# A change to a kernel

A Trainium2 kernel in raw Bass for eight cores. Each change is traced through the code before it is run; then its result is given, and at the end why.

## The inputs

From the reference program:

~~~python
kernel_name = 'mk_seq_preln_d2_jaxref_1024_8afe0c'
~~~

The reference program's inputs, by name, type and shape, before any split over the cores:

~~~text
L0_attn_x: float32 [8, 2048, 1024]
L0_attn_W_DQ: float32 [512, 64]
L0_attn_W_UQ: float32 [64, 512]
L0_attn_W_DKV: float32 [1024, 64]
L0_attn_W_UKV: float32 [128, 1024]
L0_attn_W_QR: float32 [64, 64]
L0_attn_W_KR: float32 [64, 64]
L0_attn_W_O: float32 [64, 64]
L0_attn_q_norm_w: float32 [64]
L0_attn_k_norm_w: float32 [64]
L0_ffn_weight: float32 [1024, 1024]
L1_attn_W_dq: float32 [256, 1024]
L1_attn_W_uq: float32 [1024, 256]
L1_attn_W_dkv: float32 [256, 1024]
L1_attn_W_uk: float32 [1024, 256]
L1_attn_W_uv: float32 [1024, 256]
L1_attn_W_o: float32 [1024, 1024]
L1_ffn_W1: float32 [1024, 4096]
L1_ffn_b1: float32 [4096]
L1_ffn_quantum_phases: float32 [4096]
L1_ffn_quantum_weights_real: float32 [4096]
L1_ffn_quantum_weights_imag: float32 [4096]
L1_ffn_W2: float32 [4096, 1024]
L1_ffn_b2: float32 [1024]
~~~

## The kernel

This version passes the check below. Parts that the changes do not touch are left out, as marked.

~~~python
import math
import numpy as np
import concourse.bass as bass
import concourse.mybir as mybir
from concourse.bass_utils import run_bass_kernel_spmd
F32 = mybir.dt.float32
BF16 = mybir.dt.bfloat16
AF = mybir.ActivationFunctionType
OP = mybir.AluOpType
AX = mybir.AxisListType
T = 2048
D = 1024
NCH = 8
NQ = 4
QW = 512
NKC = 16
HD = 64
RMS_EPS = 1.1920929e-07
LN_EPS = 1e-5
DFF = 4096
# ... lines 21 to 26 stand in the diff
SBANK = (0, 1, 4, 5)
PBANK = (2, 3, 7)
class Sig:
    def __init__(self, nc, name, counted, known):
        self.sem = nc.semaphore(name).__enter__()
        self.name, self.counted, self.known, self.n = name, counted, known, 0
    def up(self, *step):
        self.n += 1
        self.counted[(self.name, *step)] = self.n
        return self.sem, 1
    def up16(self, *step):
        self.n += 16
        self.counted[(self.name, *step)] = self.n
        return self.sem, 16
    def at(self, *step):
        return self.sem, self.known[(self.name, *step)] if self.known else 1
def blocks():
    return [(h, qq, kc) for h in range(16) for qq in range(NQ) for kc in range(4 * qq + 4)]
# ... lines 45 to 51 left out
class Kernel:
    def __init__(self, known):
        self.nc = bass.Bass("TRN2", target_bir_lowering=False)
        self.counted = {}
# ... lines 56 to 58 left out
    def sig(self, name):
        return Sig(self.nc, name, self.counted, self.known)
    def declare_dram(self):
        self.dr = {}
        for name, shape, dt in (
# ... lines 64 to 69 left out
                ("wuv1", [D, 256], F32), ("wo1T", [D, D], F32), ("w1p", [DFF, D], F32),
                ("w2", [DFF, D], F32), ("b1", [32, 128], F32), ("th1", [32, 128], F32),
                ("qwr", [32, 128], F32), ("qwi", [32, 128], F32), ("b2", [8, 128], F32),
                ("ident", [128, 128], F32), ("mask", [128, 4 * QW], BF16),
                ("identb", [128, 128], BF16), ("all1", [128, 128], F32),
                ("one1", [1, 128], F32), ("ones2b", [128, 2], F32), ("onesb2", [2, 128], F32)):
            self.dr[name] = self.nc.dram_tensor(name, shape, dt, kind="ExternalInput").ap()
        self.y_out = self.nc.dram_tensor("y_out", [T, D], F32, kind="ExternalOutput").ap()
    def sb(self, name, shape, dt=F32):
        return self.nc.alloc_sbuf_tensor(name, list(shape), dt)
    def ov(self, name, shape, dt, off):
# ... lines 81 to 87 stand in the diff
        self.I128 = self.sb("I128", [128, 128])
        self.ALL1 = self.sb("ALL1", [128, 128])
        self.ONES2B = self.sb("ONES2B", [128, 2])
        self.ONESB2 = self.sb("ONESB2", [2, 128])
        self.ONE1 = self.sb("ONE1", [1, 128])
        self.SM = self.sb("SM", [128, 64])
        self.ROWS = self.sb("ROWS", [2, QW])
        self.SC = [self.sb(f"SC_{i}", [128, QW]) for i in range(4)]
        self.RBF = self.sb("RBF", [128, QW])
        self.TMPE = self.sb("TMPE", [128, QW])
        self.I128B = self.sb("I128B", [128, 128], BF16)
        self.VEC = self.sb("VECL", [128, 192])
        self.TR32 = self.sb("TR32", [32, 128])
        self.base = self.nc.sbuf_top - 104 * K
        self.PS = [self.nc.alloc_psum_tensor(f"PS{i}", [128, QW], F32) for i in range(8)]
# ... lines 103 to 145 left out
        self.CKV = [self.ov(f"CKV{i}", [128, T], F32, i * 8 * K) for i in range(2)]
        self.UU = [self.ov(f"UU{i}", [128, T], F32, 16 * K + i * 8 * K) for i in range(2)]
        self.WA = [self.ov(f"L1W{i}", [128, T], F32, 48 * K + i * 8 * K) for i in range(2)]
        self.WUQT = self.ov("WUQT", [128, T], F32, 94 * K)
        self.QP = self.ov("QP", [128, T], F32, 48 * K)
        self.KHD = self.ov("KHD", [128, T], F32, 56 * K)
        self.VFA1 = self.ov("VFA1", [128, T], F32, 64 * K)
        self.VFB1 = self.ov("VFB1", [128, T], F32, 72 * K)
        self.XNH = self.ov("XNH", [128, 8 * QW], BF16, 0)
# ... lines 155 to 165 stand in the diff
        self.const_ld = self.sig("const_ld")
        self.w0a_ld = self.sig("w0a_ld")
        self.diag_ld = self.sig("diag_ld")
        self.wpa_ld, self.wpb_ld = self.sig("wpa_ld"), self.sig("wpb_ld")
        self.wtr_ld = [self.sig(f"wtr_ld{i}") for i in range(2)]
# ... lines 171 to 179 stand in the diff
        for i in range(16):
            e.dma_start(out=self.TM[i][:], in_=self.dr["x_in"][128 * i:128 * (i + 1), :]).then_inc(*self.x_ld[i].up16("x"))
        e.dma_start(out=self.I128[:, :], in_=self.dr["ident"][:, :]).then_inc(*self.ident_ld.up16("i"))
        for nm, dst in (("mask", self.MSK), ("all1", self.ALL1), ("one1", self.ONE1), ("ones2b", self.ONES2B),
                        ("onesb2", self.ONESB2), ("identb", self.I128B)):
            e.dma_start(out=dst[:, :], in_=self.dr[nm][:, :]).then_inc(*self.const_ld.up16("all"))
    def pe_entry(self, e):
        e.wait_ge(*self.ident_ld.at("i"))
        for c in range(NCH):
            for g in range(4):
# ... lines 190 to 192 left out
                for j in range(4):
                    tt = 4 * g + j
                    if c == 0:
                        e.wait_ge(*self.x_ld[tt].at("x"))
# ... lines 197 to 199 left out
    def dve_entry(self, e):
        for c in range(NCH):
            for g in range(4):
                n = 4 * c + g
                e.wait_ge(*self.pe.at("xT", n))
                e.tensor_copy(self.X[c][:, QW * g:QW * (g + 1)], self.PS[g % 2][:]).then_inc(*self.dve.up("x", n))
    def pe_ln(self, e, ln, qq):
        cols = slice(QW * qq, QW * (qq + 1))
        if qq:
            e.wait_ge(*self.act.at("ln_m2", ln, qq - 1))
        for c in range(NCH):
            e.matmul(self.PS[4][:], self.ALL1[:], self.X[c][:, cols], start=(c == 0), stop=(c == 7)).then_inc(*self.pe.up("ln_s", ln, qq, c))
            e.wait_ge(*self.act.at("ln_sq", ln, qq, c))
            e.matmul(self.PS[5][:], self.ALL1[:], self.SC[c % 2][:], start=(c == 0), stop=(c == 7)).then_inc(*self.pe.up("ln_q", ln, qq, c))
    def act_ln(self, e, ln, qq):
        cols = slice(QW * qq, QW * (qq + 1))
        for c in range(NCH):
# ... lines 217 to 220 left out
            e.activation(self.SC[c % 2][:], self.X[c][:, cols], AF.Square).then_inc(*self.act.up("ln_sq", ln, qq, c))
        e.wait_ge(*self.pe.at("ln_q", ln, qq, 7))
        e.activation(self.MU[:, cols], self.PS[4][:], AF.Identity, scale=1.0 / D).then_inc(*self.act.up("mu", ln, qq))
        if qq:
            e.wait_ge(*self.act.at("rb", ln, qq - 1))
        e.activation(self.SC[2][:], self.PS[5][:], AF.Identity, scale=1.0 / D).then_inc(*self.act.up("ln_m2", ln, qq))
        e.wait_ge(*self.act.at("mu", ln, qq))
        e.activation(self.SC[3][:], self.MU[:, cols], AF.Square).then_inc(*self.act.up("ln_mu2", ln, qq))
# ... lines 229 to 231 left out
        e.activation(self.RBC[:, cols], self.SC[3][:], AF.Exp, scale=-0.5).then_inc(*self.act.up("rb", ln, qq))
    def dve_ln(self, e, ln, qq):
        e.wait_ge(*self.act.at("ln_mu2", ln, qq))
        e.tensor_tensor(self.SC[2][:], self.SC[2][:], self.SC[3][:], OP.subtract).then_inc(*self.dve.up("ln_sub", ln, qq))
        e.wait_ge(*self.dve.at("ln_sub", ln, qq))
        e.tensor_single_scalar(self.SC[2][:], self.SC[2][:], LN_EPS, OP.add).then_inc(*self.dve.up("ln_var", ln, qq))
    def pe_head(self, e, L, h, kt, qt, vt, rows):
        half = h % 2
        hs_ctx, hs_z = (HI, LO) if half else (LO, HI)
        for qq in range(NQ):
# ... lines 242 to 244 left out
            for kc in range(kcmax + 2):
                if kc < kcmax:
# ... lines 247 to 255 left out
                    mm.then_inc(*self.pe.up("S", L, n))
# ... lines 257 to 268 left out
    def pe_ctx(self, e, L, w):
# ... lines 270 to 273 left out
        e.matmul(self.PS[6][hs_ctx, :], self.I128[hs_z, hs_z], self.RBF[hs_z, :], start=True, stop=True).then_inc(*self.pe.up("rzT", L, w))
    def act_head(self, e, L, h, col):
# ... lines 276 to 279 left out
        for qq in range(NQ):
            kcmax = 4 * qq + 4
            w = 4 * h + qq
            for kc in range(kcmax):
# ... lines 284 to 286 left out
                e.wait_ge(*self.pe.at("S", L, n))
                e.activation(self.E32[kc % 3][:], self.PS[SBANK[n % 4]][:], AF.Exp, bias=negc).then_inc(*self.act.up("exp", L, n))
# ... lines 289 to 291 left out
            e.activation(self.TMPE[hs_z, :], self.PS[PBANK[w % 3]][hs_z, :], AF.Ln).then_inc(*self.act.up("lnz", L, w))
            e.wait_ge(*self.act.at("lnz", L, w))
            e.activation(self.RBF[hs_z, :], self.TMPE[hs_z, :], AF.Exp, scale=-1.0).then_inc(*self.act.up("rz", L, w))
# ... lines 295 to 300 left out
    def dve_ctx(self, e, L, w):
        h, qq = w // 4, w % 4
# ... lines 303 to 305 left out
        e.tensor_copy(self.RBF[hs, :], self.PS[6][hs, :]).then_inc(*self.dve.up("rzc", L, w))
        e.wait_ge(*self.dve.at("rzc", L, w))
        e.tensor_tensor(self.TMPE[hs, :], self.PS[PBANK[w % 3]][hs, :], self.RBF[hs, :], OP.mult).then_inc(*self.dve.up("ctx", L, w))
        e.wait_ge(*self.dve.at("ctx", L, w))
        e.tensor_tensor(x, x, self.TMPE[hs, :], OP.add).then_inc(*self.dve.up("xadd", L, w))
    def dve_bound(self, e, L, h, qt, kt, col):
        e.tensor_reduce(self.SC[0][:, 0:1], qt[:, 0:T], AX.X, OP.max, apply_absolute_value=True).then_inc(*self.dve.up("bq", L, h))
        e.tensor_reduce(self.SC[0][:, 1:2], kt[:, 0:T], AX.X, OP.max, apply_absolute_value=True).then_inc(*self.dve.up("bk", L, h))
        e.wait_ge(*self.act.at("bnorm", L, h))
        e.tensor_tensor(self.SC[0][:, 6:7], self.SC[0][:, 4:5], self.SC[0][:, 5:6], OP.mult).then_inc(*self.dve.up("bprod", L, h))
        e.wait_ge(*self.dve.at("bprod", L, h))
        e.tensor_scalar(self.SM[:, col:col + 1], self.SC[0][:, 6:7], 43.0, -1.0, OP.min, OP.mult).then_inc(*self.dve.up("negc", L, h))
# ... lines 318 to 325 left out
    def sp_l0a(self, e):
        for nm, dst, cols in (("wdq", self.W_DQ, 64), ("wuqT", self.W_UQ, 64), ("wdkv", self.W_DKV, 64), ("wukvT", self.W_UKV, 128)):
            for ch in range(self.dr[nm].shape[0] // 128):
                e.dma_start(out=dst[:, cols * ch:cols * (ch + 1)], in_=self.dr[nm][128 * ch:128 * (ch + 1), :]).then_inc(*self.w0a_ld.up16("all"))
        for hs in (LO, HI):
            for nm, dst in (("wqrT", self.W_QR), ("wkrT", self.W_KR), ("woT", self.W_O)):
                e.dma_start(out=dst[hs, :], in_=self.dr[nm][:, :]).then_inc(*self.w0a_ld.up16("all"))
            for nm, col in (("qnw", 0), ("knw", 1)):
                e.dma_start(out=self.SM[hs, col:col + 1], in_=self.dr[nm][0:1, :]).then_inc(*self.w0a_ld.up16("all"))
        e.wait_ge(*self.dve.at("diag"))
        for tn, c0 in ((self.EQT, 0), (self.EKT, 64), (self.WOE2, 128)):
            e.dma_start(out=tn[64:128, 64:128], in_=self.STG[:, c0:c0 + 64]).then_inc(*self.diag_ld.up16("all"))
# ... lines 338 to 360 left out
        for tn, c0 in ((self.EQT, 0), (self.EKT, 64), (self.WOE2, 128)):
# ... lines 362 to 459 left out
    def dve_l0a(self, e, c):
        if c:
            e.wait_ge(*self.pe.at("PV", 0, 80 * c - 1))
        for i in range(11):
# ... lines 464 to 473 left out
                    e.tensor_copy(self.VFB[:, 128 * kc + 64:128 * (kc + 1)], self.PS[2 + kc % 2][:, 64:128]).then_inc(*self.dve.up("V", c, kc))
# ... lines 475 to 480 left out
            if 2 <= i <= 9:
# ... lines 482 to 484 left out
                rb = self.RSBP[k % 2]
# ... lines 486 to 573 left out
        for tt in range(16):
# ... lines 575 to 588 left out
        for qq in range(NQ):
# ... lines 590 to 614 left out
            e.tensor_copy(self.AT[m][:], self.PS[2][0:128, 0:256]).then_inc(*self.dve.up("at", m))
# ... lines 616 to 650 left out
        for tt in range(16):
# ... lines 652 to 675 left out
        for qq in range(NQ):
# ... lines 677 to 709 left out
    def pool_l0f(self, e):
        e.wait_ge(*self.pe.at("vef", 1, 1))
        e.wait_ge(*self.act.at("rb", 1, 3))
        for tt in range(16):
# ... lines 714 to 721 left out
        for qq in range(NQ):
            cols = slice(QW * qq, QW * (qq + 1))
            e.wait_ge(*self.dve.at("rab", qq))
            for cp in range(0, NCH, 2):
# ... lines 726 to 731 left out
                for j in range(2):
                    d = self.XN[:, QW * j:QW * (j + 1)]
                    e.tensor_tensor(d, self.X[cp + j][:, cols], self.MU[:, cols], OP.subtract).then_inc(*self.pool.up("qs", qq, cp, j))
                    e.wait_ge(*self.pool.at("qs", qq, cp, j))
                    e.tensor_tensor(d, d, self.RBC[:, cols], OP.mult).then_inc(*self.pool.up("qn", qq, cp, j))
# ... lines 737 to 741 left out
            for m in range(NCH):
                e.wait_ge(*self.dve.at("ff0", qq, m))
                e.tensor_tensor(self.X[m][:, cols], self.X[m][:, cols], self.SC[2 + m % 2][:], OP.add).then_inc(*self.pool.up("ff0", qq, m))
    def act_l0f(self, e):
        e.wait_ge(*self.dve.at("sm30"))
        for qq in range(NQ):
            for cp in range(0, NCH, 2):
# ... lines 749 to 753 left out
                e.activation(self.U[:], self.XN[:], AF.Identity, bias=self.SM[:, 30:31], scale=1.0).then_inc(*self.act.up("u", qq, cp))
                e.wait_ge(*self.act.at("u", qq, cp))
                e.activation(self.R[:], self.U[:], AF.Copy).then_inc(*self.act.up("r", qq, cp))
    def sp_l1a(self, e):
        e.wait_ge(*self.act.at("rb", 2, 3))
        e.wait_ge(*self.pool.at("ff0", 3, 7))
        for nm, dst in (("wdq1T", self.WA[0]), ("wdkv1T", self.WA[1])):
            for ch in range(8):
                e.dma_start(out=dst[:, 256 * ch:256 * (ch + 1)], in_=self.dr[nm][128 * ch:128 * (ch + 1), :]).then_inc(*self.w1a_ld.up16("down"))
        for ch in range(2):
            e.dma_start(out=self.WUQT[:, 1024 * ch:1024 * (ch + 1)], in_=self.dr["wuq1T"][128 * ch:128 * (ch + 1), :]).then_inc(*self.w1b_ld.up16("up"))
        for k, (nm, nch) in enumerate((("b1", 32), ("b2", 8), ("qwr", 32), ("th1", 32), ("qwi", 32))):
            if k:
                e.wait_ge(*self.pe.at("vecT", k - 1))
            e.dma_start(out=self.TR32[0:nch, :], in_=self.dr[nm][0:nch, :]).then_inc(*self.tr_ld.up16(k))
    def pe_l1a_down(self, e):
        e.wait_ge(*self.w1a_ld.at("down"))
        for qq in range(NQ):
            if qq:
                e.wait_ge(*self.dve.at("lat", qq - 1))
            for c in range(NCH):
                e.wait_ge(*self.dve.at("xn1", qq, c))
# ... lines 776 to 779 left out
    def dve_l1a_down(self, e):
        for qq in range(NQ):
            cols = slice(QW * qq, QW * (qq + 1))
            for c in range(NCH):
# ... lines 784 to 787 left out
                e.tensor_tensor(self.SC[0][:], self.X[c][:, cols], self.MU[:, cols], OP.subtract).then_inc(*self.dve.up("xs1", qq, c))
                e.wait_ge(*self.dve.at("xs1", qq, c))
                e.tensor_tensor(self.SC[0][:], self.SC[0][:], self.RBC[:, cols], OP.mult).then_inc(*self.dve.up("xn1", qq, c))
# ... lines 791 to 802 left out
    def pe_l1a(self, e, c):
# ... lines 804 to 808 left out
        if c == 2:
            for k, (c0, nch) in enumerate(((64, 32), (96, 8), (104, 32), (0, 32), (32, 32))):
# ... lines 811 to 813 left out
                e.transpose(self.PS[7][0:128, 0:nch], self.TR32[0:nch, :], self.I128[0:nch, 0:nch]).then_inc(*self.pe.up("vecT", k))
        for qq in range(NQ):
# ... lines 816 to 818 left out
        for qq in range(NQ):
# ... lines 820 to 823 left out
        for kc in range(NKC):
# ... lines 825 to 840 left out
        for qq in range(NQ):
            e.wait_ge(*self.pe.at("q1", c, qq))
            e.tensor_copy(self.QP[:, QW * qq:QW * (qq + 1)], self.PS[2 + qq][:]).then_inc(*self.dve.up("q1", c, qq))
        for qq in range(NQ):
            e.wait_ge(*self.pe.at("k1", c, qq))
            e.tensor_copy(self.KHD[:, QW * qq:QW * (qq + 1)], self.PS[2 + qq][:]).then_inc(*self.dve.up("k1", c, qq))
        for kc in range(NKC):
# ... lines 848 to 862 left out
    def dve_l1f_prologue(self, e):
        V, S = self.VEC, self.SC[1]
        for k, (c0, nch) in enumerate(((64, 32), (96, 8), (104, 32), (0, 32), (32, 32))):
            e.wait_ge(*self.pe.at("vecT", k))
            e.tensor_copy(V[:, c0:c0 + nch], self.PS[7][0:128, 0:nch]).then_inc(*self.dve.up("vec", k))
        e.wait_ge(*self.dve.at("vec", 4))
        e.tensor_copy(S[:, 96:128], V[:, 0:32]).then_inc(*self.dve.up("tsin"))
        e.wait_ge(*self.dve.at("tsin"))
        e.tensor_copy(V[:, 136:168], S[:, 96:128]).then_inc(*self.dve.up("ts2"))
# ... lines 872 to 874 left out
        e.tensor_scalar(V[:, 136:168], S[:, 96:128], 1.0, PI_F / 2.0, OP.mult, OP.add).then_inc(*self.dve.up("ts3"))
        e.wait_ge(*self.dve.at("ts3"))
        self.dve_rred(e, 136, "cos")
        e.wait_ge(*self.act.at("cos"))
        e.tensor_tensor(self.SC[2][:, 32:64], self.SC[2][:, 0:32], V[:, 32:64], OP.mult)
        e.tensor_tensor(self.SC[3][:, 32:64], self.SC[3][:, 0:32], V[:, 104:136], OP.mult).then_inc(*self.dve.up("ph_a"))
        e.wait_ge(*self.dve.at("ph_a"))
        e.tensor_tensor(self.SC[2][:, 32:64], self.SC[2][:, 32:64], self.SC[3][:, 32:64], OP.add).then_inc(*self.dve.up("ph_b"))
        e.wait_ge(*self.dve.at("ph_b"))
        e.scalar_tensor_tensor(V[:, 32:64], self.SC[2][:, 32:64], 0.1, V[:, 32:64], OP.mult, OP.mult)
# ... lines 885 to 902 stand in the diff
        e.scalar_tensor_tensor(V[:, c0:c0 + 32], S[:, 64:96], -TPI_LO, V[:, c0:c0 + 32], OP.mult, OP.add).then_inc(*self.dve.up(nm, "lo"))
        e.wait_ge(*self.dve.at(nm, "lo"))
    def act_l1f_prologue(self, e):
        e.wait_ge(*self.dve.at("sin", "lo"))
        e.activation(self.SC[2][:, 0:32], self.VEC[:, 136:168], AF.Sin).then_inc(*self.act.up("sin"))
        e.wait_ge(*self.dve.at("cos", "lo"))
        e.activation(self.SC[3][:, 0:32], self.VEC[:, 136:168], AF.Sin).then_inc(*self.act.up("cos"))
# ... lines 910 to 1113 stand in the diff
        e.wait_ge(*self.dve.at("x", 31))
        for qq in range(NQ):
            self.pe_ln(e, 0, qq)
        self.pe_l0a_weights(e)
        e.wait_ge(*self.act.at("rb", 0, 3))
        for c in range(NCH):
            self.pe_l0a(e, c)
        e.wait_ge(*self.dve.at("xadd", 0, 63))
        for qq in range(NQ):
            self.pe_ln(e, 1, qq)
        e.wait_ge(*self.act.at("rb", 1, 3))
        self.pe_l0f(e)
        e.wait_ge(*self.pool.at("ff0", 3, 7))
        for qq in range(NQ):
            self.pe_ln(e, 2, qq)
        e.wait_ge(*self.act.at("rb", 2, 3))
        self.pe_l1a_down(e)
        for c in range(NCH):
            self.pe_l1a(e, c)
        e.wait_ge(*self.dve.at("xadd", 1, 63))
        for qq in range(NQ):
# ... lines 1135 to 1141 stand in the diff
            self.act_ln(e, 0, qq)
        for c in range(NCH):
            self.act_l0a(e, c)
        e.wait_ge(*self.dve.at("xadd", 0, 63))
        for qq in range(NQ):
            self.act_ln(e, 1, qq)
        self.act_l0f(e)
        e.wait_ge(*self.pool.at("ff0", 3, 7))
        for qq in range(NQ):
            self.act_ln(e, 2, qq)
        for c in range(NCH):
            self.act_l1a(e, c)
        e.wait_ge(*self.dve.at("xadd", 1, 63))
        for qq in range(NQ):
            self.act_ln(e, 3, qq)
        self.act_l1f(e)
    def run_dve(self, e):
        self.dve_entry(e)
        for qq in range(NQ):
            self.dve_ln(e, 0, qq)
        e.wait_ge(*self.act.at("rb", 0, 3))
# ... lines 1163 to 1165 left out
        for qq in range(NQ):
            self.dve_ln(e, 1, qq)
        e.wait_ge(*self.act.at("rb", 1, 3))
        self.dve_l0f(e)
        for qq in range(NQ):
            self.dve_ln(e, 2, qq)
        e.wait_ge(*self.act.at("rb", 2, 3))
        self.dve_l1a_down(e)
        for c in range(NCH):
            self.dve_l1a(e, c)
        for qq in range(NQ):
# ... lines 1177 to 1183 stand in the diff
        self.pool_l0f(e)
        self.pool_l1f(e)
    def run_sp(self, e):
        self.sp_entry(e)
        self.sp_l0a(e)
# ... lines 1189 to 1195 stand in the diff
            block.tensor(self.run_pe)
            block.vector(self.run_dve)
            block.scalar(self.run_act)
            block.gpsimd(self.run_pool)
            block.sync(self.run_sp)
        return self.nc
def build_program():
    first = Kernel({})
    first.build()
    return Kernel(first.counted).build()
# ... lines 1206 to 1265 left out
def kernel(**inputs):
    nc = _get_nc()
    in_maps = [_host_inputs(inputs, c) for c in range(8)]
    res = run_bass_kernel_spmd(nc, in_maps, core_ids=list(range(8)))
    return np.stack([r["y_out"] for r in res.results]).astype(np.float32)
~~~

## The check

Each version is built for the chip and then run in the instruction-level simulator with its race detector on. The run must end, and the outputs must be finite and agree with the reference within bounds. A version can fail by a data race, a semaphore race, a deadlock, NaN or inf, wrong values, a read of memory that it has not written, or a refusal by the build. The simulator fills memory that was never written with NaN and refuses most reads of bytes that still belong to an earlier tile.

## Change 1, to the kernel above

~~~diff
--- before.py
+++ after.py
@@ -21,6 +21,9 @@
 FCW = 128
 NFC = DFF // FCW
 PI_F = float(np.float32(math.pi))
+MAGIC = 12582912.0
+INV2PI = float(np.float32(1.0 / (2.0 * math.pi)))
+SIN_SCALE = 6.2831845
 TPI_HI = float(np.float32(2.0 * math.pi))
 TPI_LO = float(np.float32(2.0 * math.pi - float(np.float32(2.0 * math.pi))))
 LO, HI = slice(0, 64), slice(64, 128)
@@ -81,7 +84,8 @@
         return self.nc.alloc_sbuf_tensor_at(name, list(shape), dt, offset=self.base + off)
     def allocate(self):
         K = 1024
-        self.X = [self.sb(f"X{c}", [128, T]) for c in range(NCH)]
+        self.XA = self.sb("XA", [128, NCH, T])
+        self.X = [self.XA[:, c, :] for c in range(NCH)]
         self.MU = self.sb("MU", [128, T])
         self.RBC = self.sb("RBC", [128, T])
         self.E32 = [self.sb(f"E32_{i}", [128, QW]) for i in range(3)]
@@ -155,11 +159,12 @@
         self.XNL = self.ov("XNL", [128, 8 * QW], BF16, 8 * K)
         self.ACH = self.ov("ACH", [128, 32 * QW], BF16, 16 * K)
         self.ACL = self.ov("ACL", [128, 32 * QW], BF16, 48 * K)
-        self.W1F = [self.ov(f"W1F{i}", [128, 1024], F32, 80 * K + i * 4096) for i in range(2)]
-        self.WH = [self.ov(f"W1H{i}", [128, 1024], BF16, 88 * K + i * 4096) for i in range(2)]
-        self.WL = [self.ov(f"W1L{i}", [128, 1024], BF16, 90 * K + i * 4096) for i in range(2)]
-        self.W2F = [self.ov(f"W2F{i}", [128, 1024], F32, 96 * K + i * 4096) for i in range(2)]
-        self.XO = [self.ov(f"XO{i}", [128, 1024], F32, 40 * K + i * 4096) for i in range(2)]
+        self.WF = [self.ov(f"WF{i}", [128, 1024], F32, 80 * K + i * 4096) for i in range(3)]
+        self.WH = [self.ov(f"WH{i}", [128, 1024], BF16, 92 * K + i * 2048) for i in range(3)]
+        self.WL = [self.ov(f"WL{i}", [128, 1024], BF16, 98 * K + i * 2048) for i in range(3)]
+        self.TB = [self.E32[0], self.E32[1], self.E32[2], self.RBF]
+        self.FB = [self.TMPE, self.SC[0]]
+        self.XT = [self.SC[1], self.SC[2]]
     def signals(self):
         self.x_ld = [self.sig(f"x_ld{i}") for i in range(16)]
         self.ident_ld = self.sig("ident_ld")
@@ -171,9 +176,8 @@
         self.rowr_ld = self.sig("rowr_ld")
         self.w1a_ld, self.w1b_ld = self.sig("w1a_ld"), self.sig("w1b_ld")
         self.tr_ld = self.sig("tr_ld")
-        self.w1f_ld = [self.sig(f"w1f_ld{i}") for i in range(2)]
-        self.w2f_ld = [self.sig(f"w2f_ld{i}") for i in range(2)]
-        self.y_st = [self.sig(f"y_st{i}") for i in range(2)]
+        self.wf_ld = [self.sig(f"wf_ld{i}") for i in range(3)]
+        self.y_st = self.sig("y_st")
         self.pe, self.dve = self.sig("pe_step"), self.sig("dve_step")
         self.act, self.pool = self.sig("act_step"), self.sig("pool_step")
     def sp_entry(self, e):
@@ -885,18 +889,12 @@
         e.scalar_tensor_tensor(V[:, 0:32], V[:, 64:96], 0.1, V[:, 0:32], OP.mult, OP.add).then_inc(*self.dve.up("th"))
         e.wait_ge(*self.dve.at("th"))
         self.dve_rred(e, 0, "theta")
+        e.tensor_single_scalar(V[:, 0:32], V[:, 0:32], INV2PI, OP.mult).then_inc(*self.dve.up("turns"))
     def dve_rred(self, e, c0, nm):
         V, S = self.VEC, self.SC[1]
-        e.tensor_scalar(S[:, 0:32], V[:, c0:c0 + 32], 1.0 / (2 * math.pi), 8.5, OP.mult, OP.add).then_inc(*self.dve.up(nm, "t"))
+        e.tensor_single_scalar(S[:, 0:32], V[:, c0:c0 + 32], INV2PI, OP.mult).then_inc(*self.dve.up(nm, "t"))
         e.wait_ge(*self.dve.at(nm, "t"))
-        e.tensor_copy(S[:, 32:64], S[:, 0:32]).then_inc(*self.dve.up(nm, "c"))
-        e.wait_ge(*self.dve.at(nm, "c"))
-        for k in (8.0, 4.0, 2.0, 1.0):
-            e.tensor_scalar(S[:, 64:96], S[:, 32:64], k, k, OP.is_ge, OP.mult).then_inc(*self.dve.up(nm, "b", k))
-            e.wait_ge(*self.dve.at(nm, "b", k))
-            e.tensor_tensor(S[:, 32:64], S[:, 32:64], S[:, 64:96], OP.subtract).then_inc(*self.dve.up(nm, "s", k))
-            e.wait_ge(*self.dve.at(nm, "s", k))
-        e.scalar_tensor_tensor(S[:, 64:96], S[:, 0:32], -8.0, S[:, 32:64], OP.add, OP.subtract).then_inc(*self.dve.up(nm, "n"))
+        e.tensor_scalar(S[:, 64:96], S[:, 0:32], MAGIC, MAGIC, OP.add, OP.subtract).then_inc(*self.dve.up(nm, "n"))
         e.wait_ge(*self.dve.at(nm, "n"))
         e.scalar_tensor_tensor(V[:, c0:c0 + 32], S[:, 64:96], -TPI_HI, V[:, c0:c0 + 32], OP.mult, OP.add).then_inc(*self.dve.up(nm, "hi"))
         e.wait_ge(*self.dve.at(nm, "hi"))
@@ -910,204 +908,236 @@
     def sp_l1f(self, e):
         e.wait_ge(*self.pe.at("v1", 7, 15))
         e.wait_ge(*self.pe.at("PV", 1, 639))
+        for g in range(64 * NQ):
+            qq, stage, i = g // 64, g // 32 % 2, g % 32
+            if g >= 3:
+                e.wait_ge(*self.dve.at("wl", g - 3))
+            src = self.dr["w2" if stage else "w1p"]
+            e.dma_start(out=self.WF[g % 3][:], in_=src[128 * i:128 * (i + 1), :]).then_inc(*self.wf_ld[g % 3].up16(g))
+            if qq and stage == 0 and i in (13, 19, 25, 31):
+                self.sp_y(e, 4 * (qq - 1) + (i - 13) // 6)
+        for tt in range(12, 16):
+            self.sp_y(e, tt)
+        e.wait_ge(*self.y_st.at(15))
+    def sp_y(self, e, tt):
+        e.wait_ge(*self.act.at("yT", tt))
+        e.wait_ge(*self.dve.at("yT", tt))
+        e.dma_start(out=self.y_out[128 * tt:128 * (tt + 1), :].rearrange("p (c j) -> p c j", c=NCH),
+                    in_=self.XA[:, :, 128 * tt:128 * (tt + 1)]).then_inc(*self.y_st.up16(tt))
+    def act_wh(self, e, g):
+        if g < 64 * NQ:
+            e.wait_ge(*self.wf_ld[g % 3].at(g))
+            if g >= 3:
+                e.wait_ge(*self.pe.at("tile", g - 3))
+            e.activation(self.WH[g % 3][:], self.WF[g % 3][:], AF.Copy).then_inc(*self.act.up("wh", g))
+    def dve_wl(self, e, g):
+        if g < 64 * NQ:
+            e.wait_ge(*self.act.at("wh", g))
+            e.tensor_tensor(self.WL[g % 3][:], self.WF[g % 3][:], self.WH[g % 3][:], OP.subtract).then_inc(*self.dve.up("wl", g))
+    def act_turns(self, e, qq, fc):
+        n = NFC * qq + fc
+        e.wait_ge(*self.pe.at("tile", 64 * qq + fc))
+        if n >= 4:
+            e.wait_ge(*self.pool.at("acl", n - 4))
+        e.activation(self.TB[n % 4][:], self.PS[fc % 4][:], AF.Identity, bias=self.VEC[:, fc:fc + 1],
+                     scale=0.1 * INV2PI).then_inc(*self.act.up("turns", n))
+    def act_sine(self, e, n):
+        e.wait_ge(*self.dve.at("frac", n))
+        e.activation(self.TB[n % 4][:], self.FB[n % 2][:], AF.Sin, scale=SIN_SCALE).then_inc(*self.act.up("sine", n))
+    def act_ach(self, e, n):
+        qq, fc = n // NFC, n % NFC
+        e.wait_ge(*self.dve.at("a", n))
+        if qq and fc == 0:
+            e.wait_ge(*self.pe.at("tile", 64 * qq - 1))
+        e.activation(self.ACH[:, QW * fc:QW * (fc + 1)], self.TB[n % 4][:], AF.Copy).then_inc(*self.act.up("ach", n))
+    def act_xnh(self, e, qq, c):
+        e.wait_ge(*(self.pool.at("xn2", qq, c) if qq or c % 2 else self.dve.at("xn2", qq, c)))
+        if qq:
+            e.wait_ge(*self.pe.at("tile", 64 * qq - 33))
+        e.activation(self.XNH[:, QW * c:QW * (c + 1)], self.XT[c % 2][:], AF.Copy).then_inc(*self.act.up("xnh", qq, c))
+    def act_y(self, e, tt):
+        e.wait_ge(*self.pe.at("yT", tt))
+        e.activation(self.XA[:, 0:4, 128 * tt:128 * (tt + 1)], self.PS[4 + 2 * (tt % 2)][:].rearrange("p (c j) -> p c j", c=4),
+                     AF.Copy).then_inc(*self.act.up("yT", tt))
+    def dve_y(self, e, tt):
+        e.wait_ge(*self.pe.at("yT", tt))
+        e.tensor_copy(self.XA[:, 4:8, 128 * tt:128 * (tt + 1)],
+                      self.PS[5 + 2 * (tt % 2)][:].rearrange("p (c j) -> p c j", c=4)).then_inc(*self.dve.up("yT", tt))
+    def act_l1f(self, e):
+        for g in range(2):
+            self.act_wh(e, g)
+        for c in range(NCH):
+            self.act_xnh(e, 0, c)
+        for g in range(64 * NQ):
+            qq, stage, i = g // 64, g // 32 % 2, g % 32
+            n = NFC * qq + i
+            if stage == 0:
+                if i:
+                    self.act_turns(e, qq, i - 1)
+                self.act_wh(e, g + 2)
+                if i > 1:
+                    self.act_ach(e, n - 2)
+                if i:
+                    self.act_sine(e, n - 1)
+                if qq and i in (12, 18, 24, 30):
+                    self.act_y(e, 4 * (qq - 1) + (i - 12) // 6)
+            else:
+                if i == 0:
+                    self.act_turns(e, qq, 31)
+                self.act_wh(e, g + 2)
+                if i == 0:
+                    self.act_ach(e, n + 30)
+                    self.act_sine(e, n + 31)
+                if i == 1:
+                    self.act_ach(e, n + 30)
+                if qq + 1 < NQ and 3 <= i < 11:
+                    self.act_xnh(e, qq + 1, i - 3)
+        for tt in range(12, 16):
+            self.act_y(e, tt)
+    def dve_frac(self, e, n):
+        e.wait_ge(*self.act.at("turns", n))
+        if n >= 2:
+            e.wait_ge(*self.act.at("sine", n - 2))
+        e.tensor_scalar(self.FB[n % 2][:], self.TB[n % 4][:], MAGIC, MAGIC, OP.add, OP.subtract).then_inc(*self.dve.up("whole", n))
+        e.wait_ge(*self.dve.at("whole", n))
+        e.tensor_tensor(self.FB[n % 2][:], self.TB[n % 4][:], self.FB[n % 2][:], OP.subtract).then_inc(*self.dve.up("frac", n))
+    def dve_a(self, e, n):
+        fc = n % NFC
+        t = self.TB[n % 4]
+        e.wait_ge(*self.act.at("sine", n))
+        e.scalar_tensor_tensor(t[:], t[:], self.VEC[:, 32 + fc:33 + fc], self.PS[fc % 4][:], OP.mult, OP.add).then_inc(*self.dve.up("q", n))
+        e.wait_ge(*self.dve.at("q", n))
+        e.tensor_scalar(t[:], t[:], self.VEC[:, 64 + fc:65 + fc], 0.0, OP.add, OP.max).then_inc(*self.dve.up("a", n))
+    def dve_l1f(self, e):
+        for g in range(2):
+            self.dve_wl(e, g)
+        for c in range(0, NCH, 2):
+            self.xn_first(e, self.dve, c)
+        for g in range(64 * NQ):
+            qq, stage, i = g // 64, g // 32 % 2, g % 32
+            n = NFC * qq + i
+            if stage == 0:
+                if i:
+                    self.dve_frac(e, n - 1)
+                self.dve_wl(e, g + 2)
+                if i:
+                    self.dve_a(e, n - 1)
+                if qq and i in (12, 18, 24, 30):
+                    self.dve_y(e, 4 * (qq - 1) + (i - 12) // 6)
+            else:
+                if i == 0:
+                    self.dve_frac(e, n + 31)
+                self.dve_wl(e, g + 2)
+                if i == 0:
+                    self.dve_a(e, n + 31)
+                if i == 31:
+                    for m in range(NCH):
+                        x = self.X[m][:, QW * qq:QW * (qq + 1)]
+                        e.wait_ge(*self.pe.at("h2m", qq, m))
+                        e.scalar_tensor_tensor(x, self.PS[m][:], self.VEC[:, 96 + m:97 + m], x, OP.add, OP.add).then_inc(*self.dve.up("res", qq, m))
+        for tt in range(12, 16):
+            self.dve_y(e, tt)
+    def xn_first(self, e, own, c):
+        self.xn(e, own, 0, c)
+    def xn(self, e, own, qq, c):
+        cols = slice(QW * qq, QW * (qq + 1))
+        t = self.XT[c % 2]
+        if c >= 2:
+            e.wait_ge(*own.at("xnl", qq, c - 2))
+        elif qq == 1:
+            e.wait_ge(*self.dve.at("xnl", 0, 6))
+        e.tensor_tensor(t[:], self.X[c][:, cols], self.MU[:, cols], OP.subtract).then_inc(*own.up("xn1", qq, c))
+        e.wait_ge(*own.at("xn1", qq, c))
+        e.tensor_tensor(t[:], t[:], self.RBC[:, cols], OP.mult).then_inc(*own.up("xn2", qq, c))
+        e.wait_ge(*own.at("xn2", qq, c))
+        e.wait_ge(*self.act.at("xnh", qq, c))
+        e.tensor_tensor(self.XNL[:, QW * c:QW * (c + 1)], t[:], self.XNH[:, QW * c:QW * (c + 1)], OP.subtract).then_inc(*own.up("xnl", qq, c))
+    def pool_l1f(self, e):
+        e.wait_ge(*self.act.at("rb", 3, 3))
+        for c in range(1, NCH, 2):
+            self.xn_first(e, self.pool, c)
         for qq in range(NQ):
             for fc in range(NFC):
                 n = NFC * qq + fc
-                if fc >= 2:
-                    e.wait_ge(*self.dve.at("w1l", n - 2))
-                elif qq:
-                    e.wait_ge(*self.dve.at("w1l", n - 2))
-                e.dma_start(out=self.W1F[fc % 2][:], in_=self.dr["w1p"][128 * fc:128 * (fc + 1), :]).then_inc(*self.w1f_ld[fc % 2].up16(n))
-            for kc in range(NFC):
-                n = NFC * qq + kc
-                if kc >= 2:
-                    e.wait_ge(*self.dve.at("w2l", n - 2))
-                else:
-                    if qq:
-                        e.wait_ge(*self.dve.at("w2l", n - 2))
-                e.dma_start(out=self.W2F[kc % 2][:], in_=self.dr["w2"][128 * kc:128 * (kc + 1), :]).then_inc(*self.w2f_ld[kc % 2].up16(n))
-    def act_wsplit(self, e, which, n):
-        i = n % 2
-        if which == 1:
-            e.wait_ge(*self.w1f_ld[i].at(n))
-            if n >= 2:
-                e.wait_ge(*(self.pe.at("h1", n - 2) if n % NFC >= 2 else self.pe.at("h2", n - 2)))
-            e.activation(self.WH[i][:], self.W1F[i][:], AF.Copy).then_inc(*self.act.up("w1h", n))
-        else:
-            e.wait_ge(*self.w2f_ld[i].at(n))
-            e.wait_ge(*(self.pe.at("h2", n - 2) if n % NFC >= 2 else self.pe.at("h1", n - n % NFC + 30 + n % NFC)))
-            e.activation(self.WH[i][:], self.W2F[i][:], AF.Copy).then_inc(*self.act.up("w2h", n))
-    def dve_wsplit(self, e, which, n):
-        i = n % 2
-        if which == 1:
-            e.wait_ge(*self.act.at("w1h", n))
-            e.tensor_tensor(self.WL[i][:], self.W1F[i][:], self.WH[i][:], OP.subtract).then_inc(*self.dve.up("w1l", n))
-        else:
-            e.wait_ge(*self.act.at("w2h", n))
-            e.tensor_tensor(self.WL[i][:], self.W2F[i][:], self.WH[i][:], OP.subtract).then_inc(*self.dve.up("w2l", n))
-    def act_l1f(self, e):
+                e.wait_ge(*self.act.at("ach", n))
+                e.tensor_tensor(self.ACL[:, QW * fc:QW * (fc + 1)], self.TB[n % 4][:], self.ACH[:, QW * fc:QW * (fc + 1)], OP.subtract).then_inc(*self.pool.up("acl", n))
+            if qq + 1 < NQ:
+                for c in range(NCH):
+                    self.xn(e, self.pool, qq + 1, c)
+    def pe_l1f(self, e):
         for qq in range(NQ):
             for fc in range(NFC):
-                n = NFC * qq + fc
-                if fc + 1 < NFC:
-                    self.act_wsplit(e, 1, n + 1)
-                if fc == NFC - 2:
-                    self.act_wsplit(e, 2, NFC * qq)
-                bank = self.PS[fc % 4]
-                e.wait_ge(*self.pe.at("h1", n))
-                if n:
-                    e.wait_ge(*self.act.at("relu", n - 1))
-                e.activation(self.SC[0][:], bank[:], AF.Identity, bias=self.VEC[:, fc:fc + 1], scale=0.1).then_inc(*self.act.up("arg", n))
-                e.activation(self.SC[1][:], bank[:], AF.Identity, bias=self.VEC[:, 64 + fc:65 + fc], scale=1.0).then_inc(*self.act.up("hid", n))
-                e.wait_ge(*self.pool.at("wrap", n))
-                e.activation(self.SC[2][:], self.SC[0][:], AF.Sin).then_inc(*self.act.up("sine", n))
-                e.wait_ge(*self.dve.at("q", n))
-                if fc == 0 and qq:
-                    e.wait_ge(*self.pe.at("h2", NFC * qq - 1))
-                e.activation(self.ACH[:, QW * fc:QW * (fc + 1)], self.SC[0][:], AF.Relu)
-                e.activation(self.SC[3][:], self.SC[0][:], AF.Relu).then_inc(*self.act.up("relu", n))
-            for kc in range(NFC):
-                n = NFC * qq + kc
-                if kc + 1 < NFC:
-                    self.act_wsplit(e, 2, n + 1)
-                if qq + 1 < NQ and kc == 30:
-                    self.act_wsplit(e, 1, NFC * (qq + 1))
-    def dve_l1f(self, e):
-        e.wait_ge(*self.w1f_ld[0].at(0))
-        e.tensor_copy(self.WH[0][:], self.W1F[0][:]).then_inc(*self.dve.up("w1h0"))
-        e.wait_ge(*self.dve.at("w1h0"))
-        e.tensor_tensor(self.WL[0][:], self.W1F[0][:], self.WH[0][:], OP.subtract).then_inc(*self.dve.up("w1l", 0))
-        for qq in range(NQ):
-            cols = slice(QW * qq, QW * (qq + 1))
-            if qq == 0:
-                for c in range(NCH):
-                    self.dve_xn(e, 0, c)
-            for fc in range(NFC):
-                n = NFC * qq + fc
-                if fc + 1 < NFC:
-                    self.dve_wsplit(e, 1, n + 1)
-                if fc == NFC - 2:
-                    self.dve_wsplit(e, 2, NFC * qq)
-                if n:
-                    e.wait_ge(*self.pool.at("acl", n - 1))
-                e.wait_ge(*self.act.at("arg", n))
-                e.tensor_scalar(self.SC[2][:], self.SC[0][:], PI_F, TPI_HI, OP.is_ge, OP.mult).then_inc(*self.dve.up("ge", n))
-                e.tensor_scalar(self.SC[3][:], self.SC[0][:], -PI_F, TPI_HI, OP.is_le, OP.mult).then_inc(*self.dve.up("le", n))
-                e.wait_ge(*self.dve.at("le", n))
-                e.tensor_tensor(self.SC[0][:], self.SC[0][:], self.SC[2][:], OP.subtract).then_inc(*self.dve.up("wrap", n))
-                e.wait_ge(*self.act.at("sine", n))
-                e.scalar_tensor_tensor(self.SC[0][:], self.SC[2][:], self.VEC[:, 32 + fc:33 + fc], self.SC[1][:], OP.mult, OP.add).then_inc(*self.dve.up("q", n))
-            for kc in range(NFC):
-                n = NFC * qq + kc
-                if kc + 1 < NFC:
-                    self.dve_wsplit(e, 2, n + 1)
-                if kc < NCH and qq + 1 < NQ:
-                    self.dve_xn(e, qq + 1, kc)
-                if qq + 1 < NQ and kc == 30:
-                    self.dve_wsplit(e, 1, NFC * (qq + 1))
-            for m in range(NCH):
-                e.wait_ge(*self.pe.at("h2m", qq, m))
-                e.scalar_tensor_tensor(self.X[m][:, cols], self.PS[m][:], 0.0, self.X[m][:, cols], OP.add, OP.add).then_inc(*self.dve.up("res", qq, m))
-        e.wait_ge(*self.dve.at("res", 3, 7))
-        for m in range(NCH):
-            for qq in range(NQ):
-                cols = slice(QW * qq, QW * (qq + 1))
-                e.tensor_scalar_add(self.X[m][:, cols], self.X[m][:, cols], self.VEC[:, 96 + m:97 + m]).then_inc(*self.dve.up("y", m, qq))
-    def dve_xn(self, e, qq, c):
-        cols = slice(QW * qq, QW * (qq + 1))
-        if qq:
-            e.wait_ge(*self.pe.at("h1", NFC * qq - 1))
-            if c == 0:
-                e.wait_ge(*self.act.at("relu", NFC * qq - 1))
-                e.wait_ge(*self.dve.at("q", NFC * qq - 1))
-        if c:
-            e.wait_ge(*self.dve.at("xnl", qq, c - 1))
-        e.tensor_tensor(self.SC[0][:], self.X[c][:, cols], self.MU[:, cols], OP.subtract).then_inc(*self.dve.up("xs2", qq, c))
-        e.wait_ge(*self.dve.at("xs2", qq, c))
-        e.tensor_tensor(self.SC[0][:], self.SC[0][:], self.RBC[:, cols], OP.mult).then_inc(*self.dve.up("xn2", qq, c))
-        e.wait_ge(*self.dve.at("xn2", qq, c))
-        e.tensor_copy(self.XNH[:, QW * c:QW * (c + 1)], self.SC[0][:]).then_inc(*self.dve.up("xnh", qq, c))
-        e.wait_ge(*self.dve.at("xnh", qq, c))
-        e.tensor_tensor(self.XNL[:, QW * c:QW * (c + 1)], self.SC[0][:], self.XNH[:, QW * c:QW * (c + 1)], OP.subtract).then_inc(*self.dve.up("xnl", qq, c))
-    def pool_l1f(self, e):
-        for qq in range(NQ):
-            for fc in range(NFC):
-                n = NFC * qq + fc
-                e.wait_ge(*self.dve.at("wrap", n))
-                e.tensor_tensor(self.SC[0][:], self.SC[0][:], self.SC[3][:], OP.add).then_inc(*self.pool.up("wrap", n))
-                e.wait_ge(*self.act.at("relu", n))
-                e.tensor_tensor(self.ACL[:, QW * fc:QW * (fc + 1)], self.SC[3][:], self.ACH[:, QW * fc:QW * (fc + 1)], OP.subtract).then_inc(*self.pool.up("acl", n))
-    def pe_l1f(self, e):
-        for qq in range(NQ):
-            for fc in range(NFC):
-                n = NFC * qq + fc
-                bank = self.PS[fc % 4]
-                if fc >= 4:
-                    e.wait_ge(*self.act.at("hid", n - 4))
-                elif qq:
-                    e.wait_ge(*self.dve.at("res", qq - 1, fc))
-                for kc in range(8):
-                    for pi in range(3):
-                        if kc == 0:
-                            if pi == 0:
-                                e.wait_ge(*(self.act.at("w1h", n) if n else self.dve.at("w1h0")))
-                            if pi == 2:
-                                e.wait_ge(*self.dve.at("w1l", n))
-                        if fc == 0 and pi < 2:
-                            e.wait_ge(*self.dve.at("xnl" if pi else "xnh", qq, kc))
-                        w = (self.WH, self.WH, self.WL)[pi][n % 2]
-                        a = (self.XNH, self.XNL, self.XNH)[pi]
-                        mm = e.matmul(bank[:], w[:, FCW * kc:FCW * (kc + 1)], a[:, QW * kc:QW * (kc + 1)],
-                                      start=(kc == 0 and pi == 0), stop=(kc == 7 and pi == 2))
-                mm.then_inc(*self.pe.up("h1", n))
-            for kc in range(NFC):
-                n = NFC * qq + kc
-                for m in range(NCH):
-                    for pi in range(3):
-                        if m == 0:
-                            if pi == 0:
-                                e.wait_ge(*self.act.at("w2h", n))
-                                e.wait_ge(*self.act.at("relu", n))
-                            if pi == 1:
-                                e.wait_ge(*self.pool.at("acl", n))
-                            if pi == 2:
-                                e.wait_ge(*self.dve.at("w2l", n))
-                        if kc == 0 and m < 4 and pi == 0:
-                            e.wait_ge(*self.act.at("hid", NFC * qq + 28 + m))
-                        if kc == 0 and m >= 4 and pi == 0 and qq:
-                            e.wait_ge(*self.dve.at("res", qq - 1, m))
-                        w = (self.WH, self.WH, self.WL)[pi][n % 2]
-                        a = (self.ACH, self.ACL, self.ACH)[pi]
-                        mm = e.matmul(self.PS[m][:], w[:, 128 * m:128 * (m + 1)], a[:, QW * kc:QW * (kc + 1)],
-                                      start=(kc == 0 and pi == 0), stop=(kc == 31 and pi == 2))
-                    if kc == 31:
-                        mm.then_inc(*self.pe.up("h2m", qq, m))
-                if kc < 31:
-                    mm.then_inc(*self.pe.up("h2", n))
-                else:
-                    self.pe.counted[("pe_step", "h2", n)] = self.pe.n
-    def pe_exit(self, e):
-        for tt in range(16):
-            for c in range(NCH):
-                if tt == 0:
-                    e.wait_ge(*self.dve.at("res", 3, c))
-                else:
-                    e.wait_ge(*self.dve.at("yT", tt - 1, c))
-                e.wait_ge(*self.dve.at("y", c, tt // 4))
-                e.transpose(self.PS[c][:, 0:128], self.X[c][:, 128 * tt:128 * (tt + 1)], self.I128[:]).then_inc(*self.pe.up("yT", tt, c))
-    def dve_exit(self, e):
-        for tt in range(16):
-            if tt >= 2:
-                e.wait_ge(*self.y_st[tt % 2].at(tt - 2))
-            for c in range(NCH):
-                e.wait_ge(*self.pe.at("yT", tt, c))
-                e.tensor_copy(self.XO[tt % 2][:, 128 * c:128 * (c + 1)], self.PS[c][:, 0:128]).then_inc(*self.dve.up("yT", tt, c))
-    def sp_exit(self, e):
-        for tt in range(16):
-            e.wait_ge(*self.dve.at("yT", tt, 7))
-            e.dma_start(out=self.y_out[128 * tt:128 * (tt + 1), :], in_=self.XO[tt % 2][:]).then_inc(*self.y_st[tt % 2].up16(tt))
-        for i in range(2):
-            e.wait_ge(*self.y_st[i].at(14 + i))
+                self.pe_up(e, qq, fc)
+                if qq and fc in (11, 17, 23, 29):
+                    self.pe_y(e, 4 * (qq - 1) + (fc - 11) // 6)
+            for kc in range(2):
+                self.pe_down(e, qq, kc, range(4, 8))
+            for kc in range(2):
+                self.pe_down(e, qq, kc, range(4))
+            for kc in range(2, NFC):
+                self.pe_down(e, qq, kc, range(8))
+        for tt in range(12, 16):
+            self.pe_y(e, tt)
+    def pe_up(self, e, qq, fc):
+        g, n = 64 * qq + fc, NFC * qq + fc
+        bank = self.PS[fc % 4]
+        if fc >= 4:
+            e.wait_ge(*self.dve.at("q", n - 4))
+        elif qq:
+            e.wait_ge(*self.dve.at("res", qq - 1, fc))
+        for kc in range(8):
+            for pi in range(3):
+                if kc == 0 and pi == 0:
+                    e.wait_ge(*self.act.at("wh", g))
+                if kc == 0 and pi == 2:
+                    e.wait_ge(*self.dve.at("wl", g))
+                if fc == 0 and pi == 0:
+                    e.wait_ge(*self.act.at("xnh", qq, kc))
+                if fc == 0 and pi == 1:
+                    e.wait_ge(*(self.pool if qq or kc % 2 else self.dve).at("xnl", qq, kc))
+                w = (self.WH, self.WH, self.WL)[pi][g % 3]
+                a = (self.XNH, self.XNL, self.XNH)[pi]
+                mm = e.matmul(bank[:], w[:, FCW * kc:FCW * (kc + 1)], a[:, QW * kc:QW * (kc + 1)],
+                              start=(kc == 0 and pi == 0), stop=(kc == 7 and pi == 2))
+        mm.then_inc(*self.pe.up("tile", g))
+    def pe_down(self, e, qq, kc, ms):
+        g, n = 64 * qq + 32 + kc, NFC * qq + kc
+        for m in ms:
+            for pi in range(3):
+                if m == ms[0] and pi == 0:
+                    e.wait_ge(*self.act.at("wh", g))
+                    e.wait_ge(*self.act.at("ach", n))
+                if m == ms[0] and pi == 1:
+                    e.wait_ge(*self.pool.at("acl", n))
+                if m == ms[0] and pi == 2:
+                    e.wait_ge(*self.dve.at("wl", g))
+                if kc == 0 and pi == 0:
+                    if m < 4:
+                        e.wait_ge(*self.dve.at("q", NFC * qq + 28 + m))
+                    elif qq:
+                        e.wait_ge(*self.act.at("yT", 4 * qq - 1))
+                        e.wait_ge(*self.dve.at("yT", 4 * qq - 1))
+                w = (self.WH, self.WH, self.WL)[pi][g % 3]
+                a = (self.ACH, self.ACL, self.ACH)[pi]
+                mm = e.matmul(self.PS[m][:], w[:, 128 * m:128 * (m + 1)], a[:, QW * kc:QW * (kc + 1)],
+                              start=(kc == 0 and pi == 0), stop=(kc == 31 and pi == 2))
+            if kc == 31:
+                mm.then_inc(*self.pe.up("h2m", qq, m))
+                if m == 7:
+                    self.pe.counted[("pe_step", "tile", g)] = self.pe.n
+            elif m == (7 if kc >= 2 else 3):
+                mm.then_inc(*self.pe.up("tile", g))
+    def pe_y(self, e, tt):
+        for c in range(NCH):
+            if tt % 4 == 0:
+                e.wait_ge(*self.dve.at("res", tt // 4, c))
+            if tt >= 2 and c == 0:
+                e.wait_ge(*self.act.at("yT", tt - 2))
+            if tt >= 2 and c == 4:
+                e.wait_ge(*self.dve.at("yT", tt - 2))
+            mm = e.transpose(self.PS[4 + 2 * (tt % 2) + c // 4][:, 128 * (c % 4):128 * (c % 4 + 1)],
+                             self.X[c][:, 128 * tt:128 * (tt + 1)], self.I128[:])
+        mm.then_inc(*self.pe.up("yT", tt))
     def run_pe(self, e):
         self.pe_entry(e)
         e.wait_ge(*self.const_ld.at("all"))
@@ -1135,7 +1165,6 @@
             self.pe_ln(e, 3, qq)
         e.wait_ge(*self.act.at("rb", 3, 3))
         self.pe_l1f(e)
-        self.pe_exit(e)
     def run_act(self, e):
         e.wait_ge(*self.dve.at("x", 31))
         for qq in range(NQ):
@@ -1177,7 +1206,6 @@
             self.dve_ln(e, 3, qq)
         e.wait_ge(*self.act.at("rb", 3, 3))
         self.dve_l1f(e)
-        self.dve_exit(e)
     def run_pool(self, e):
         for c in range(NCH):
             self.pool_l0a(e, c)
@@ -1189,7 +1217,6 @@
         self.sp_l0f(e)
         self.sp_l1a(e)
         self.sp_l1f(e)
-        self.sp_exit(e)
     def build(self):
         self.signals()
         with self.nc.Block() as block:
~~~

### Trace

1. Hunks in the diff's order.
 - Constants: MAGIC, INV2PI and SIN_SCALE are added.
 - Allocate: one XA [128, 8, T] with `self.X` as slices of it.
 - Overlay: WF, WH and WL have three slots each. TB reuses E32 and RBF, FB reuses TMPE and SC[0], XT reuses SC[1] and SC[2]. W1F, W2F and XO go.
 - Signals: wf_ld has three entries and y_st becomes one.
 - Prologue: range reduction uses MAGIC, and a "turns" multiply is added.
 - Layer-1 FFN: SP, ACT, DVE, Pool and PE are rewritten, with the output transposes of quarter qq-1 woven into quarter qq on banks 4 to 7.
 - Run functions: the separate exit functions go.

2. Space. X had 8 tensors of 8 KiB, and XA is 64 KiB, so nothing changes there. In the overlay WF spans 80K to 92K, WH 92K to 98K and WL 98K to 104K. The window is `sbuf_top - 104 * K`, so it fits exactly. XNH, XNL, ACH and ACL end at 8K, 16K, 48K and 80K. Who used 88K to 92K before is partly in left-out lines. SP's first load waits `pe.at("PV", 1, 639)`, the last PV.

3. Arithmetic. With b1 already folded into theta, turns = 0.1·INV2PI·h + theta·INV2PI. Adding and subtracting 1.5·2^23 in fp32 rounds to an integer, so frac lies in [-0.5, 0.5], and 0.5·6.2831845 = 3.14159225 is below pi. Then q = sine·amp + h and a = max(q + b1, 0), as in the old relu(sine·amp + h + b1). b2 moves into the res instruction as its scalar, still added once.

4. Does ACT see the "turns" write to VEC before its bias read? `act_xnh(0, 0)` waits on a DVE count that lies after "turns", and it precedes every `act_turns`. That is ordered.

5. First normalisation. DVE takes c = 0, 2, 4, 6 in SC[1], and Pool takes 1, 3, 5, 7 in SC[2]. Both start after rb(3, 3), which follows the last LN reads. c = 2 waits xnl(0, 0), and that followed xnh(0, 0), so no reader of XT remains. At qq = 1, c = 0, Pool waits `dve.at("xnl", 0, 6)`. XNH is rewritten after tile 64·qq-33, the last up tile of the previous quarter, and XNL follows through xnh.

6. TB and FB rotation. At n = 4, turns writes TB[0] after acl(0), which follows ach(0). At n = 2, whole writes FB[0] after sine(0). `pe_up` at fc = 4 waits q(0), which follows turns(0), so bank 0 is free. ach covers 0 to 29 in stage 0, then 30 and 31 in stage 1 at i = 0 and 1, so none is missed.

7. Stage 1 order on PE: kc 0 and 1 on banks 4 to 7, then on 0 to 3. kc = 0 with m < 4 waits q(32·qq+28+m), which DVE issues at stage 1, i = 0, after `dve_wl(34)`. That needs wh(34), which needs tile 31. No cycle shows there for qq = 0.

8. Output weaving at qq = 1: can SP, ACT and PE all reach the first output? PE runs `pe_y(0)` after `pe_up(1, 11)`. ACT at i = 12 is g = 76. In order it issues `act_turns(1, 11)`, `self.act_wh(e, g + 2)` = wh(78), ach, sine, and only then `act_y(0)`.

9. wh(78) begins with `e.wait_ge(*self.wf_ld[g % 3].at(g))`, which is wf_ld[0] at load 78. Loads on wf_ld[0] come at g = 0, 3, ..., 75, 78, so 75 is number 26 and 78 is number 27. The wait needs 432, and 75 leaves 416.

10. SP at g = 77 (i = 13) issues load 77 and then `self.sp_y(e, 4 * (qq - 1) + (i - 13) // 6)` = sp_y(0). Its first line is `e.wait_ge(*self.act.at("yT", tt))` for tt = 0. Load 78 is the next trip of the same SP loop, behind that wait.

11. So ACT at wh(78) needs load 78, SP needs yT(0) from ACT before issuing load 78, and ACT issues yT(0) only after wh(78). Could a larger ACT count satisfy SP early? The act semaphore rises only by ACT's own instructions in queue order, and the skill page on PSUM in the Trainium skill states that the ScalarE queue is strict FIFO. yT(0)'s count lies above that of wh(78), so it cannot be reached. Could another load fill wf_ld[0]? Only SP's loads raise it. The circle closes on every schedule.

12. DVE does not break it. At g = 76 it issues `dve_wl(78)`, which waits wh(78), ahead of `dve_y(0)`. SP's second wait, on the DVE yT, is therefore blocked by the same load.

13. Remaining place: the final outputs. `pe_y(12)` with c = 0 waits only `dve.at("res", 3, 0)`, then transposes into PS[4]. DVE reads PS[4] in res(3, 4), which no wait has yet covered, and c = 4 into PS[5] is likewise ahead of res(3, 5). For tt = 0, 4 and 8 the bank is safe, since pe_up at fc = 4 had waited a q that follows all eight res. So tt = 12 holds a write-after-read race on a bank, but it lies at the end of quarter 3.

14. Weighing: the wait circle of load 78, wh(78) and yT(0) is met in quarter 1 on every schedule and stops SP, ACT and DVE, with PE and Pool following. The PSUM race at tt = 12 comes later and would not be reached. The forecast is that the run deadlocks.

Verdict before the run: it deadlocks (chance of passing: 3 in 100).

### Result

The version deadlocked.

~~~text
DeadlockException: Deadlock detected!
simulate(): machine quiescent with 5 timeline(s) still parked — deadlock:
  Core 0: PE waits for DVE, DVE waits for PE.
  Core 0: PE is stuck at I-5454 (EventSemaphore, just before kernel.py:781): dve_step (Sem133) is 1439 and must be >= 1989. DVE I-19944 (TensorTensor, kernel.py:792) would add 1, but comes 1 instruction after I-19943, where DVE is stuck; 1374 more instructions would add to it.
  Core 0: DVE is stuck at I-19943 (EventSemaphore, just before kernel.py:792): pe_step (Sem132) is 2308 and must be >= 2309. PE I-5458 (Matmult, kernel.py:782) would add 1, but comes 4 instructions after I-5454, where PE is stuck; 1952 more instructions would add to it.
  Core 0: SP is stuck at I-31675 (EventSemaphore, just before kernel.py:772): pe_step (Sem132) is 2308 and must be >= 2729. PE I-5458 (Matmult, kernel.py:782) would add 1, but comes 4 instructions after I-5454, where PE is stuck; 1952 more instructions would add to it.
  Core 0: ACT is stuck at I-26225 (EventSemaphore, just before kernel.py:324): dve_step (Sem133) is 1439 and must be >= 1532. DVE I-19944 (TensorTensor, kernel.py:792) would add 1, but comes 1 instruction after I-19943, where DVE is stuck; 1374 more instructions would add to it.
  Core 0: PL is stuck at I-31062 (EventSemaphore, just before kernel.py:1049): act_step (Sem134) is 1180 and must be >= 2034. ACT I-26226 (Activation, kernel.py:324) would add 1, but comes 1 instruction after I-26225, where ACT is stuck; 1541 more instructions would add to it.
~~~

## Trying a fix

PE, at line 781 in `pe_l1a_down`, needs dve_step 1989 while it is 1439. DVE, before `xs1` at line 792, needs pe_step 2309, which PE adds four instructions later. PE's printed wait there is `dve.at("xn1", qq, c)`. `up` stores counts by name and step, and the change's `xn` calls `own.up("xn1", qq, c)` with DVE for qq 0, c 0, 2, 4, 6. Those later counts overwrite the down projection's entries, so PE waits for the layer-1 FFN. `xn` needs its own label; `xs2`, freed by the change, leaves the older code alone. Behind this stand the load-78 circle of steps 8 to 12, at every weave point, and step 13's bank race. SP must issue load 78 before the output wait, and `pe_y` can wait for the last `res`.

~~~diff
--- before.py
+++ after.py
@@ -915,6 +915,6 @@
             src = self.dr["w2" if stage else "w1p"]
             e.dma_start(out=self.WF[g % 3][:], in_=src[128 * i:128 * (i + 1), :]).then_inc(*self.wf_ld[g % 3].up16(g))
-            if qq and stage == 0 and i in (13, 19, 25, 31):
-                self.sp_y(e, 4 * (qq - 1) + (i - 13) // 6)
+            if qq and g % 64 in (14, 20, 26, 32):
+                self.sp_y(e, 4 * (qq - 1) + (g % 64 - 14) // 6)
         for tt in range(12, 16):
             self.sp_y(e, tt)
@@ -1047,6 +1047,6 @@
         elif qq == 1:
             e.wait_ge(*self.dve.at("xnl", 0, 6))
-        e.tensor_tensor(t[:], self.X[c][:, cols], self.MU[:, cols], OP.subtract).then_inc(*own.up("xn1", qq, c))
-        e.wait_ge(*own.at("xn1", qq, c))
+        e.tensor_tensor(t[:], self.X[c][:, cols], self.MU[:, cols], OP.subtract).then_inc(*own.up("xs2", qq, c))
+        e.wait_ge(*own.at("xs2", qq, c))
         e.tensor_tensor(t[:], t[:], self.RBC[:, cols], OP.mult).then_inc(*own.up("xn2", qq, c))
         e.wait_ge(*own.at("xn2", qq, c))
@@ -1130,6 +1130,6 @@
     def pe_y(self, e, tt):
         for c in range(NCH):
-            if tt % 4 == 0:
-                e.wait_ge(*self.dve.at("res", tt // 4, c))
+            if tt % 4 == 0 and c == 0:
+                e.wait_ge(*self.dve.at("res", tt // 4, 7))
             if tt >= 2 and c == 0:
                 e.wait_ge(*self.act.at("yT", tt - 2))
~~~

With its own label, `xn` no longer moves the counts that `pe_l1a_down` waits for. SP issues load 78 before sp_y(0), so wh(78), wl(78) and both yT(0) can follow; the fourth output of a quarter falls at g % 64 = 32, after the load its ACT trip needs. `res` 7 covers PS[4] and PS[5]. Space is unchanged. The risks are a left-out user of 88K to 92K, another label shared with left-out lines, and a value outside the Sin range; a pass is likelier. Chance of passing: 80 in 100.

The patched version passed the check.

The run confirms that the patched version finishes and agrees with the reference; no chip ran it. It cures the label clash, but no run tested the other two hunks alone. "SP must issue load 78" is too strong: ACT and DVE could also copy output 0 before wh(78) and wl(78). Waiting for `res` 7 also gives up overlap between the first transposes into PS[4] and `res` 5 to 7. `up` and `up16` still overwrite a repeated label silently.

## Why change 1 failed

A threshold is looked up by signal name, label and step in the dictionary that the first build filled, and the last record wins. The passing kernel's `dve_xn` used "xs2" and "xn2" beside the down projection's "xs1" and "xn1", so these two stages did not overwrite each other's entries. By the code, the wrong threshold is in the program, so a chip would hang too (not run).

The trace in hindsight. The outcome was reached by a wrong cause: the label clash was missed, and step 5 checked the new `xn` without its labels.

Step 14 is false: "is met in quarter 1 on every schedule"; the run stops in `pe_l1a_down`, before the layer-1 FFN. Step 7 is false: "which DVE issues at stage 1, i = 0" holds only for m = 3; q for m = 0 to 2 comes in stage 0.

The circle of steps 8 to 12 recounts correctly (416 against 432) and would have blocked later (not run). The patched version lacks it: SP stores at `g % 64 in (14, 20, 26, 32)`, after load 78. Step 13's race is real in the code, not run, though its "waits only" passes over the waits for the yT of tt = 10, which come before these res and do not cover them; in the patched version `pe_y` waits for the last `res` before its first transpose. The results settle neither, since no run had one of them alone. Step 2 leaned on left-out lines.

To carry over. Where semaphore thresholds are looked up by label from a first build, check each label and step that a rewritten stage records against those recorded elsewhere on the same signal: where both repeat, the last record wins, and a wait meant for the earlier record asks for the later count.
